# A change to a kernel

A Trainium2 kernel in Tile for eight cores. Each change is traced through the code before it is run; then its result is given, and at the end why.

## The inputs

From the reference program:

~~~python
kernel_name = 'mk_xattn_ffn_d2_seqx_r8_5a8808'
~~~

The reference program's inputs, by name, type and shape, before any split over the cores:

~~~text
x: bfloat16 [32, 128, 128]
ctx_1024: bfloat16 [32, 128, 128]
L0_xattn_W_q: bfloat16 [128, 128]
L0_xattn_W_k: bfloat16 [128, 128]
L0_xattn_W_v: bfloat16 [128, 128]
L0_xattn_W_o: bfloat16 [128, 128]
L0_ffn_norm_w: bfloat16 [128]
L0_ffn_wq: bfloat16 [128, 2048]
L0_ffn_keys: bfloat16 [8, 32, 2, 128]
L0_ffn_expert_down: bfloat16 [1024, 128]
L0_ffn_expert_up: bfloat16 [1024, 128]
L1_xattn_Wq: bfloat16 [128, 128]
L1_xattn_bq: bfloat16 [128]
L1_xattn_Wk: bfloat16 [128, 128]
L1_xattn_bk: bfloat16 [128]
L1_xattn_Wv: bfloat16 [128, 128]
L1_xattn_bv: bfloat16 [128]
L1_xattn_Wo: bfloat16 [128, 128]
L1_xattn_bo: bfloat16 [128]
L1_ffn_rhs: bfloat16 [128, 128]
~~~

## The kernel

This version passes the check below.

~~~python
import numpy as np
from ml_dtypes import bfloat16
import concourse.tile as tile
from concourse import bass, mybir
DT = mybir.dt
BF, FP, HF = DT.bfloat16, DT.float32, DT.float16
ALU = mybir.AluOpType
AF = mybir.ActivationFunctionType
AX = mybir.AxisListType.X
PSUM = bass.MemoryType.PSUM
NB = 4
STRIDE = (1, 2, 4, 8)
NK = (128, 64, 32, 16)
KOFF = (0, 128, 192, 224)
POFF = (0, 0, 64, 96)
RS8 = 1.0 / float(np.sqrt(8.0))
MAGIC = 12582912.0
BLOCK = object()
class Op:
    __slots__ = ("eng", "name", "fn", "args", "kw")
    def __init__(self, eng, name, fn, args, kw):
        self.eng, self.name, self.fn, self.args, self.kw = eng, name, fn, args, kw
class Alloc:
    __slots__ = ("tag", "make", "uses")
    def __init__(self, tag, make, uses):
        self.tag, self.make, self.uses = tag, make, uses
class Eng:
    def __init__(self, tag, real):
        self._tag, self._real = tag, real
    def __getattr__(self, name):
        fn = getattr(self._real, name)
        return lambda *a, **k: Op(self._tag, name, fn, a, k)
def _box(ap):
    dims = ap.ap
    ps = dims[0][0]
    p0, f0 = divmod(ap.offset, ps) if ps else (0, ap.offset)
    f1 = f0 + sum(st * (n - 1) for st, n in dims[1:])
    return p0, p0 + dims[0][1] - 1, f0, f1
def _cols(ap):
    n = 1
    for _, k in ap.ap[1:]:
        n *= k
    return n
class Streams:
    LAT = {"PE": 195, "ACT": 100, "DVE": 100, "POOL": 110}
    def __init__(self, avail, slots):
        self.free = {"PE": 0, "ACT": 1500, "DVE": 200, "POOL": 200}
        self.acc = {}
        self.avail = avail
        self.slots = slots
        self.owner = {}
        self.warm = False
        self.now = 0
    def aps(self, op):
        ws, rs = [], []
        first = True
        for k, a in list(enumerate(op.args)) + list(op.kw.items()):
            if hasattr(a, "dep_tracking_offset"):
                (ws if first else rs).append(a)
                first = False
        return ws, rs
    def dur(self, op, w, rs):
        n = _cols(w) if w is not None else 1
        psum = any(r.tensor.name in self.owner for r in rs)
        fp = w is not None and w.dtype == FP
        src = rs[0] if rs else None
        if op.eng == "PE":
            c = 0.52 if self.warm else 0.834
            n = _cols(rs[1]) if op.name == "matmul" else 128
            f = 1.0
            if src.dtype == FP:
                f = 4.0 if op.name == "matmul" else 2.0
            if op.name == "matmul" and src.ap[0][1] == 32:
                f = 0.55
            return max(27, n * c * f)
        if op.name == "preload_act_table_set":
            return 1283
        nin = max([n] + [_cols(r) for r in rs[:2]])
        if op.eng == "ACT":
            return nin * 0.833 + (145 if len(rs) > 1 else 60)
        if op.eng == "POOL":
            if op.name in ("memset", "tensor_copy"):
                return nin * 0.7 + 50
            if op.name == "tensor_scalar":
                return nin * 1.2 + 50
            return nin * 1.95 + 70
        if op.name == "memset":
            return nin * 0.5 + 60
        if op.name in ("max", "match_replace"):
            return _cols(rs[-1]) * 1.04 + 69
        if op.name == "scalar_tensor_tensor":
            return nin * 1.042 + 130
        if op.name == "tensor_scalar" and not psum:
            bf = w.dtype == BF and src.dtype == BF
            return nin * (0.27 if bf else 0.55) + 120
        if op.name == "tensor_copy" and w.dtype == BF:
            return nin * 0.52 + 66
        return nin * 1.042 + 69
    def ready(self, op):
        ws, rs = self.aps(op)
        t = 0
        for ap, wr in [(a, True) for a in ws] + [(a, False) for a in rs]:
            nm = ap.tensor.name
            b = _box(ap)
            t = max(t, self.avail.get(nm, 0))
            for ob, owr, end, eng in self.acc.get(nm, ()):
                if not (wr or owr):
                    continue
                if ob[1] < b[0] or b[1] < ob[0] or ob[3] < b[2] or b[3] < ob[2]:
                    continue
                if eng == op.eng:
                    lat = 0 if eng == "PE" else (130 if owr else 0)
                else:
                    lat = self.LAT[eng] + (70 if op.eng == "PE" else 0)
                t = max(t, end + lat)
        return max(t, self.free[op.eng])
    def done_at(self, tile):
        return max((a[2] for a in self.acc.get(tile.name, ()) if a[1]), default=0)
    def issue(self, op, start):
        ws, rs = self.aps(op)
        end = start + self.dur(op, ws[0] if ws else None, rs)
        self.free[op.eng] = end
        self.now = max(self.now, start)
        for ap, wr in [(a, True) for a in ws] + [(a, False) for a in rs]:
            nm = ap.tensor.name
            lst = self.acc.setdefault(nm, [])
            b = _box(ap)
            lst.append((b, wr, end, op.eng))
            if len(lst) > 64:
                del lst[0:16]
            own = self.owner.get(nm)
            if own and op.eng != "PE":
                own[1] -= 1
                if own[1] == 0:
                    self.slots[own[0]].append(end + 100)
        return op.fn(*op.args, **op.kw)
    def run(self, streams):
        live = [[pr, g, None, True, None] for pr, g in streams]
        while live:
            cands = []
            progress = False
            for st in list(live):
                if st[3]:
                    try:
                        st[2] = st[1].send(st[4])
                    except StopIteration:
                        live.remove(st)
                        progress = True
                        continue
                    st[4] = None
                    st[3] = False
                req = st[2]
                if req is BLOCK:
                    st[3] = True
                    continue
                if isinstance(req, Alloc):
                    sl = self.slots[req.tag]
                    if not sl:
                        continue
                    t = sl.pop(0)
                    tile = req.make()
                    self.owner[tile.name] = [req.tag, req.uses]
                    self.avail[tile.name] = t
                    st[3], st[4] = True, tile
                    progress = True
                    break
                t = self.ready(req)
                key = (t, st[0])
                cands.append((t, st[0], st, req.eng))
            else:
                if not cands:
                    if progress:
                        continue
                    assert not live, "streams are stuck"
                    return
                t, _, st, eng = min(cands, key=lambda c: c[0])
                t, _, st, eng = min((c for c in cands if c[3] == eng and c[0] <= t + 200), key=lambda c: c[1])
                st[4] = self.issue(st[2], t)
                st[3] = True
def input_shard_spec():
    return {
        "x": (("core_a", "core_b", "hbm"), None, None),
        "ctx_1024": (("core_a", "core_b", "hbm"), None, None),
    }
def _consts():
    i = np.arange(128)
    idm = np.eye(128, dtype=np.float32)
    sel = np.zeros((128, 1024), np.float32)
    e = np.arange(1024)
    for base in (0, 64):
        sel[base + e // 32, e] = 1.0
        sel[base + 32 + e % 32, e] = 1.0
    selA = np.zeros((128, 4, 128), np.float32)
    selB = np.zeros((128, 4, 128), np.float32)
    for g in range(4):
        selA[g, g, :] = 1.0
        for j in (1, 2, 3):
            selB[j * 4 + g, g, POFF[j]:POFF[j] + NK[j]] = 1.0
    row = np.zeros((128, 128), np.float32)
    row[0] = 1.0
    cb = np.concatenate(
        [idm, sel, selA.reshape(128, 512), selB.reshape(128, 512), row], 1
    ).astype(bfloat16)
    inv = 1.0 / 10000.0 ** (np.arange(0, 8, 2, dtype=np.float64) / 8.0)
    fr = np.outer(i, inv)
    c = np.repeat(np.cos(fr), 2, axis=1)
    s = np.repeat(np.sin(fr), 2, axis=1)
    s[:, 0::2] *= -1.0
    mask = np.zeros((128, 16), np.float32)
    mask[i, i // 8] = 1.0
    eps = np.zeros((128, 2), np.float32)
    eps[:, 0] = 1e-5
    eps[:, 1] = 1e-10
    cf = np.concatenate([idm, c, s, mask, eps, -c, -s], 1).astype(np.float32)
    return cb, cf
def kernel(tc, ins, outs):
    nc = tc.nc
    out = outs[0]
    V, S, G, T = Eng("DVE", nc.vector), Eng("ACT", nc.scalar), Eng("POOL", nc.gpsimd), Eng("PE", nc.tensor)
    cbn, cfn = _consts()
    cbd = nc.inline_tensor(cbn, name="k_cb")
    cfd = nc.inline_tensor(cfn, name="k_cf")
    from contextlib import ExitStack
    with ExitStack() as ctx:
        cp = ctx.enter_context(tc.tile_pool(name="const", bufs=1))
        wk = ctx.enter_context(tc.tile_pool(name="work", bufs=4))
        psP = ctx.enter_context(tc.tile_pool(name="psP", bufs=1, space=PSUM))
        pa = ExitStack()
        psA = pa.enter_context(tc.tile_pool(name="psA", bufs=1, space=PSUM))
        def bank(tag, dt=FP, uses=1):
            def make():
                pool = pools["B"] if tag in ("W0", "W1") else psA if tag == "X" else psP
                return pool.tile([128, 512 if dt == FP else 1024], dt, tag=tag, name=tag, bufs=BUFS.get(tag, 1))
            return Alloc(tag, make, uses)
        def tbank(dt=FP, uses=1):
            return bank("t", dt, uses)
        pools = {}
        BUFS = {"S": 3, "X": 2}
        nc.scalar.preload_act_table_set("natural_log_exp_and_others")
        x_sb = cp.tile([128, NB, 128], BF, name="x_sb")
        c_sb = cp.tile([128, NB, 128], BF, name="c_sb")
        cf = cp.tile([128, cfn.shape[1]], FP, name="cf")
        cb = cp.tile([128, cbn.shape[1]], BF, name="cb")
        w0 = cp.tile([128, 4, 128], BF, name="w0")
        w1 = cp.tile([128, 5, 128], BF, name="w1")
        wq = cp.tile([128, 2048], BF, name="wq")
        ky = cp.tile([128, 2, 2, 128], BF, name="ky")
        ed = cp.tile([128, 8, 128], BF, name="ed")
        eu = cp.tile([128, 8, 128], BF, name="eu")
        vecs = cp.tile([128, 5], BF, name="vecs")
        bo_pad = cp.tile([128, 128], BF, name="bo_pad")
        nc.sync.dma_start(out=x_sb[:], in_=ins["x"].rearrange("b t d -> t b d"))
        nc.scalar.dma_start(out=cb[:, 0:128], in_=cbd[:, 0:128])
        nc.scalar.dma_start(out=w0[:, 0, :], in_=ins["L0_xattn_W_q"][:, :])
        nc.sync.dma_start(out=c_sb[:], in_=ins["ctx_1024"].rearrange("b t d -> t b d"))
        nc.scalar.dma_start(out=cf[:], in_=cfd[:, :])
        for k, n in enumerate(("W_k", "W_v", "W_o")):
            nc.sync.dma_start(out=w0[:, k + 1, :], in_=ins["L0_xattn_" + n][:, :])
        nc.sync.dma_start(out=cb[:, 128:], in_=cbd[:, 128:])
        nc.sync.dma_start(out=wq[:], in_=ins["L0_ffn_wq"][:, :])
        nc.sync.dma_start(
            out=ky[:],
            in_=ins["L0_ffn_keys"].rearrange("(c h) k p j -> (h k) c p j", c=2),
        )
        nc.sync.dma_start(out=ed[:], in_=ins["L0_ffn_expert_down"].rearrange("(n p) d -> p n d", p=128))
        nc.sync.dma_start(out=eu[:], in_=ins["L0_ffn_expert_up"].rearrange("(n p) d -> p n d", p=128))
        for k, n in enumerate(("xattn_Wq", "xattn_Wk", "xattn_Wv", "xattn_Wo", "ffn_rhs")):
            nc.sync.dma_start(out=w1[:, k, :], in_=ins["L1_" + n][:, :])
        for k, n in enumerate(("L0_ffn_norm_w", "L1_xattn_bq", "L1_xattn_bk", "L1_xattn_bv")):
            nc.gpsimd.dma_start(out=vecs[:, k:k + 1], in_=ins[n].rearrange("(p o) -> p o", o=1))
        nc.gpsimd.memset(bo_pad[:], 0.0)
        nc.gpsimd.dma_start(out=bo_pad[0:1, :], in_=ins["L1_xattn_bo"].rearrange("(o p) -> o p", o=1))
        idb = cb[:, 0:128]
        sel = cb[:, 128:1152]
        selA = cb[:, 1152:1664].rearrange("p (g k) -> p g k", g=4)
        selB = cb[:, 1664:2176].rearrange("p (g k) -> p g k", g=4)
        onesrow = cb[:, 2176:2304]
        idf = cf[:, 0:128]
        ropeC = cf[:, 128:136]
        ropeS = cf[:, 136:144]
        hmask = cf[:, 144:160]
        eps5 = cf[:, 160:161]
        eps10 = cf[:, 161:162]
        nropeC = cf[:, 162:170]
        nropeS = cf[:, 170:178]
        lnexp, reload = [], []
        done = set()
        def after(later, earlier):
            tc.add_manual_dep(later.ins, earlier.ins.name,
                              mybir.DependencyInfo(mybir.DependencyClass.NoSync, mybir.DependencyReason.DATA),
                              reason="act table order")
        def ln_stats(src, tag):
            mv = wk.tile([128, NB, 2], FP, tag="mv" + tag, name="mv", bufs=1)
            for b in range(NB):
                st = wk.tile([128, 6], FP, tag="bnst", name="st", bufs=8)
                yield V.bn_stats(st[:], src[:, b, :])
                yield V.bn_aggr(mv[:, b, :], st[:])
            return mv
        def rsq(v, scale, bias, tag, bufs=4):
            r = wk.tile(list(v.shape), FP, tag="rs" + tag, name="r", bufs=bufs)
            i1 = yield S.activation(r[:], v, AF.Ln, bias=bias, scale=scale)
            if reload:
                after(i1, reload[-1])
            lnexp.append((yield S.activation(r[:], r[:], AF.Exp, scale=-0.5)))
            return r
        ones = cp.tile([128, 128], BF, name="ones")
        Kpad = cp.tile([128, NB, 16, 32], BF, name="Kpad")
        Qpad = cp.tile([128, NB, 16, 32], BF, name="Qpad")
        Vh = cp.tile([128, NB, 16, 9], HF, name="Vh")
        Vl = cp.tile([128, NB, 16, 9], HF, name="Vl")
        nw = cp.tile([128, 1], FP, name="nw")
        def fills():
            yield V.memset(ones[:], 1.0)
            for pad in (Qpad, Kpad):
                yield V.memset(pad[:].rearrange("p b h d -> p (b h) d")[:, :, 24:32], 0.0)
            yield V.memset(Kpad[:].rearrange("p b h d -> p (b h) d")[:, :, 24:25], 1.0)
            yield G.memset(Vh[:, :, :, 8:9], 1.0)
            yield G.memset(Vl[:, :, :, 8:9], 0.0)
            done.add("fill")
        xT = cp.tile([128, NB, 128], BF, name="xT")
        ctxT = cp.tile([128, NB, 128], BF, name="ctxT")
        wqT = cp.tile([128, 1, 128], BF, name="wqT")
        wkvT = cp.tile([128, 2, 128], BF, name="wkvT")
        woT = cp.tile([128, 1, 128], FP, name="woT")
        cs = cp.tile([128, 128], FP, name="cs")
        stats0 = {}
        def tcopy(eng, dst, src, n, ident, tag):
            p = yield bank(tag, BF)
            for k in range(n):
                yield T.transpose(p[:, k * 128:(k + 1) * 128], src(k), ident)
            yield eng(dst, p[:, 0:n * 128].rearrange("p (n t) -> p n t", n=n))
        def start_x():
            yield from tcopy(S.copy, xT[:], lambda k: x_sb[:, k, :], NB, idb, "t")
            yield from tcopy(S.copy, ctxT[:], lambda k: c_sb[:, k, :], NB, idb, "X")
            yield from tcopy(S.copy, woT[:], lambda k: w0[:, 3, :], 1, idb, "l0")
            done.add("x")
        def start_w():
            yield from tcopy(V.tensor_copy, wqT[:], lambda k: w0[:, 0, :], 1, idb, "X")
            p = yield bank("l1")
            yield T.matmul(p[:, 0:128], ones[:], wqT[:, 0, :], start=True, stop=True)
            yield S.copy(cs[:], p[:, 0:128])
            yield from tcopy(V.tensor_copy, wkvT[:], lambda k: w0[:, 1 + k, :], 2, idb, "l0")
            yield V.tensor_copy(nw[:], vecs[:, 0:1])
            done.add("w")
        def start_s():
            mv = yield from ln_stats(x_sb, "0")
            stats0["mv"] = mv
            stats0["r"] = yield from rsq(mv[:, :, 1], 1.0, eps5, "0", 1)
            done.add("s0")
        QTAG = ("t", "l1", "S", "S")
        def qkv(b0, nb=1):
            n = 16 * nb
            mv0, r0 = stats0["mv"], stats0["r"]
            pa_ = yield bank(QTAG[b0], FP, 6)
            pq, pk, pv = pa_[:, 0:128], pa_[:, 128:256], pa_[:, 256:384]
            for i in range(nb):
                yield T.matmul(pq[:, i * 128:(i + 1) * 128], xT[:, b0 + i, :], wqT[:, 0, :], start=True, stop=True)
            for i in range(nb):
                yield T.matmul(pk[:, i * 128:(i + 1) * 128], ctxT[:, b0 + i, :], wkvT[:, 0, :], start=True, stop=True)
            for i in range(nb):
                yield T.matmul(pv[:, i * 128:(i + 1) * 128], ctxT[:, b0 + i, :], wkvT[:, 1, :], start=True, stop=True)
            W_ = 128 * nb
            vh3 = Vh[:, b0:b0 + nb].rearrange("p b h d -> p (b h) d")[:, :, 0:8]
            vl3 = Vl[:, b0:b0 + nb].rearrange("p b h d -> p (b h) d")[:, :, 0:8]
            pv3 = pv[:, 0:W_].rearrange("p (n d) -> p n d", d=8)
            yield S.copy(vh3, pv3)
            u1 = wk.tile([128, n, 8], FP, tag="t1k", name="u1", bufs=2)
            u2 = wk.tile([128, n, 4, 2], FP, tag="t2k", name="u2", bufs=2)
            yield V.tensor_tensor(u1[:], pk[:, 0:W_].rearrange("p (n d) -> p n d", d=8),
                            ropeC.unsqueeze(1).to_broadcast([128, n, 8]), op=ALU.mult)
            sw = pk[:, 0:W_].rearrange("p (n k two) -> p n k two", k=4, two=2)
            sS = ropeS.rearrange("p (k two) -> p k two", two=2)
            for a in (0, 1):
                yield V.tensor_tensor(u2[:, :, :, a], sw[:, :, :, 1 - a],
                                sS[:, :, a].unsqueeze(1).to_broadcast([128, n, 4]), op=ALU.mult)
            fk = wk.tile([128, n, 8], FP, tag="ropef", name="f", bufs=4)
            yield G.tensor_tensor(fk[:], u1[:], u2[:].rearrange("p n k two -> p n (k two)"), op=ALU.add)
            t1 = wk.tile([128, nb, 16, 8], FP, tag="t1q", name="t1", bufs=2)
            t2 = wk.tile([128, nb, 16, 4, 2], FP, tag="t2q", name="t2", bufs=2)
            cC = nropeC.unsqueeze(1).to_broadcast([128, 16, 8])
            sS = nropeS.rearrange("p (k two) -> p k two", two=2)
            tt = []
            for i in range(nb):
                t = wk.tile([128, 16, 8], FP, tag="tq", name="t", bufs=4)
                yield V.scalar_tensor_tensor(t[:].rearrange("p h d -> p (h d)"), cs[:], mv0[:, b0 + i, 0:1],
                                       pq[:, i * 128:(i + 1) * 128], op0=ALU.mult, op1=ALU.subtract)
                tt.append(t)
            for i in range(nb):
                r = r0[:, b0 + i:b0 + i + 1]
                yield V.scalar_tensor_tensor(t1[:, i], tt[i][:], r, cC, op0=ALU.mult, op1=ALU.mult)
                sw = tt[i][:].rearrange("p h (k two) -> p h k two", two=2)
                for a in (0, 1):
                    yield V.scalar_tensor_tensor(t2[:, i, :, :, a], sw[:, :, :, 1 - a], r,
                                           sS[:, :, a].unsqueeze(1).to_broadcast([128, 16, 4]), op0=ALU.mult, op1=ALU.mult)
            fq = wk.tile([128, n, 8], FP, tag="ropef", name="f", bufs=4)
            yield (V if b0 < 2 else G).tensor_tensor(fq[:], t1[:].rearrange("p b h d -> p (b h) d"),
                                                t2[:].rearrange("p b h k two -> p (b h) (k two)"), op=ALU.add)
            for pad, f, lo in ((Kpad, fk, 8), (Qpad, fq, 16)):
                dst = pad[:, b0:b0 + nb].rearrange("p b h d -> p (b h) d")
                hi = dst[:, :, 0:16] if lo == 16 else dst[:, :, 0:32].rearrange("p n (a d) -> p n a d", a=2)[:, :, :, 0:8]
                if lo == 16:
                    hi = hi.rearrange("p n (a d) -> p n a d", a=2)
                yield S.copy(hi, f[:].unsqueeze(2).to_broadcast([128, n, 2, 8]))
                yield (V if b0 == 0 else G).tensor_tensor(dst[:, :, lo:lo + 8], f[:], dst[:, :, 0:8], op=ALU.subtract)
            yield V.tensor_tensor(vl3, pv3, vh3, op=ALU.subtract)
        x1 = cp.tile([128, NB, 128], FP, name="x1")
        ATAG = ("l0", "l1", "l0", "l1")
        STAG = ("X", "S", "X", "S")
        def attn0(b):
            tag = ATAG[b]
            ROWS = [slice(32 * j, 32 * j + 32) for j in range(4)]
            def tr(srcs, name):
                p = yield bank(tag, BF)
                for i, src in enumerate(srcs):
                    for g in range(4):
                        yield T.transpose(p[:, (4 * i + g) * 128:(4 * i + g + 1) * 128],
                                    src[:, b, 4 * g:4 * g + 4, :].rearrange("p h d -> p (h d)"), idb)
                n = 4 * len(srcs)
                dst = wk.tile([128, n, 128], BF, tag=name, name=name)
                yield S.copy(dst[:], p[:, 0:128 * n].rearrange("p (g t) -> p g t", g=n))
                return dst
            def scores(c, lhs, rhs):
                sc = []
                for a in (0, 1):
                    sc.append((yield bank(STAG[b])))
                for g in range(4):
                    for a in (0, 1):
                        r = ROWS[2 * c + a]
                        yield T.matmul(sc[a][:, g * 128:(g + 1) * 128], lhs[r, g, :], rhs[r, g, :], start=True, stop=True)
                return sc
            KQ = yield from tr((Kpad, Qpad), "KQ")
            KT, QT = KQ[:, 0:4, :], KQ[:, 4:8, :]
            qh = Qpad[:, b].rearrange("p (g j) d -> p j g d", j=4)
            for c in range(2):
                sc = yield from scores(c, QT, KT)
                for a in (0, 1):
                    yield V.tensor_reduce(qh[:, 2 * c + a, :, 24], sc[a][:].rearrange("p (g k) -> p g k", g=4), axis=AX, op=ALU.max, negate=True)
            QM = yield from tr((Qpad,), "QM")
            done.add("h%d" % b)
            Ps = []
            for c in range(2):
                sc = yield from scores(c, KT, QM)
                for a in (0, 1):
                    P = wk.tile([128, 4, 128], HF, tag="P0", name="P", bufs=12)
                    yield S.activation(P[:].rearrange("p g q -> p (g q)"), sc[a][:], AF.Exp, scale=RS8)
                    Ps.append(P)
            done.add("e%d" % b)
            po = yield bank(tag, FP, 2)
            po3 = po[:, 0:144].rearrange("p (h d) -> p h d", h=16)
            for j in range(4):
                for g in range(4):
                    h = 4 * g + j
                    yield T.matmul(po3[:, h, :], Ps[j][:, g, :], Vh[:, b, h, :], start=True, stop=False)
                    yield T.matmul(po3[:, h, :], Ps[j][:, g, :], Vl[:, b, h, :], start=False, stop=True)
            rin = wk.tile([128, 16], FP, tag="rin0", name="rin")
            yield V.reciprocal(rin[:], po3[:, :, 8])
            o = wk.tile([128, 16, 8], FP, tag="o", name="o")
            yield V.tensor_tensor(o[:], po3[:, :, 0:8], rin[:].unsqueeze(2).to_broadcast([128, 16, 8]), op=ALU.mult)
            p = yield bank(tag)
            yield T.transpose(p[:, 0:128], o[:].rearrange("p h d -> p (h d)"), idf)
            oT = wk.tile([128, 128], FP, tag="oT", name="oT")
            yield S.copy(oT[:], p[:, 0:128])
            p2 = yield bank(tag)
            yield T.matmul(p2[:, 0:128], oT[:], woT[:, 0, :], start=True, stop=True)
            yield V.tensor_tensor(x1[:, b, :], p2[:, 0:128], x_sb[:, b, :], op=ALU.add)
            st = wk.tile([128, 6], FP, tag="bnst", name="st", bufs=8)
            mv = wk.tile([128, 2], FP, tag="mvf", name="mv")
            yield V.bn_stats(st[:], x1[:, b, :])
            yield V.bn_aggr(mv[:], st[:])
            r = yield from rsq(mv[:, 1:2], 1.0 + 1e-5, eps10, "f", 4)
            y = wk.tile([128, 128], FP, tag="y", name="y")
            yield V.tensor_scalar(y[:], x1[:, b, :], mv[:, 0:1], r[:], op0=ALU.subtract, op1=ALU.mult)
            p = yield bank(tag, FP, 2)
            yield T.transpose(p[:, 0:128], y[:], idf)
            yield S.copy(yT[:, b, :], p[:, 0:128])
            yield S.activation(ywT[:, b, :], p[:, 0:128], AF.Copy, scale=nw[:, 0:1])
            done.add("y%d" % b)
        M = cp.tile([128, 512], FP, name="M")
        edT = cp.tile([128, 8, 128], BF, name="edT")
        def prep_m():
            kyT = cp.tile([128, 2, 2, 128], BF, name="kyT")
            p = yield tbank(BF)
            for c in range(2):
                for q in range(2):
                    yield T.transpose(p[:, (2 * c + q) * 128:(2 * c + q + 1) * 128], ky[:, c, q, :], idb)
            yield S.copy(kyT[:].rearrange("p c q j -> p (c q j)"), p[:, 0:512])
            wT = cp.tile([128, 16, 128], BF, name="wT")
            for hh in range(2):
                p = yield tbank(BF)
                for k in range(8):
                    yield T.transpose(p[:, k * 128:(k + 1) * 128], wq[:, (8 * hh + k) * 128:(8 * hh + k + 1) * 128], idb)
                yield (S.copy if hh else V.tensor_copy)(wT[:, 8 * hh:8 * hh + 8, :], p[:].rearrange("p (k d) -> p k d", k=8))
            pm = yield tbank()
            for h in range(8):
                for q in range(2):
                    yield T.matmul(pm[:, (2 * h + q) * 32:(2 * h + q + 1) * 32], wT[:, 2 * h + q, :],
                             kyT[:, h // 4, q, (h % 4) * 32:(h % 4) * 32 + 32], start=True, stop=True)
            yield V.tensor_scalar(M[:], pm[:], nw[:, 0:1], None, op0=ALU.mult)
            p = yield tbank(BF)
            for k in range(8):
                yield T.transpose(p[:, k * 128:(k + 1) * 128], ed[:, k, :], idb)
            yield S.copy(edT[:], p[:].rearrange("p (k d) -> p k d", k=8))
            done.add("M")
        wT1 = cp.tile([128, 4, 128], BF, name="wT1")
        Kbd = cp.tile([128, NB, 4, 256], BF, name="Kbd")
        VA = cp.tile([128, NB, 4, 9], BF, name="VA")
        VB = cp.tile([128, NB, 4, 27], BF, name="VB")
        qr = cp.tile([128, 128], BF, name="qr")
        rsb = cp.tile([128, 128], FP, name="rsb")
        def prep_l1():
            p = yield tbank(BF)
            for k in range(4):
                yield T.transpose(p[:, k * 128:(k + 1) * 128], w1[:, k, :], idb)
            yield S.copy(wT1[:], p[:, 0:512].rearrange("p (k d) -> p k d", k=4))
            yield G.memset(Kbd[:, :, :, 240:256], 0.0)
            pk = yield tbank()
            yield T.matmul(pk[:], wT1[:, 1, :], ctxT[:].rearrange("p b t -> p (b t)"), start=True, stop=True)
            KT1 = cp.tile([128, NB, 128], BF, name="KT1")
            yield S.activation(KT1[:].rearrange("p b t -> p (b t)"), pk[:], AF.Identity, bias=vecs[:, 2:3])
            for g in range(4):
                for j in range(4):
                    yield G.tensor_scalar(Kbd[:, :, g, KOFF[j]:KOFF[j] + NK[j]], KT1[:, :, ::STRIDE[j]],
                                    hmask[:, 4 * g + j:4 * g + j + 1], 1.0, op0=ALU.mult, op1=ALU.mult)
            cTp = cp.tile([128, NB, 128], BF, name="cTp")
            yield G.memset(cTp[:, :, 112:128], 0.0)
            for j in (1, 2, 3):
                yield G.tensor_copy(cTp[:, :, POFF[j]:POFF[j] + NK[j]], ctxT[:, :, ::STRIDE[j]])
            yield G.memset(VA[:, :, :, 8:9], 1.0)
            pv = yield tbank(FP, 4)
            for b in range(NB):
                yield T.matmul(pv[:, b * 128:(b + 1) * 128], ctxT[:, b, :], wT1[:, 2, :], start=True, stop=True)
            pv5 = pv[:].rearrange("p (b g j d) -> p b g j d", b=NB, g=4, j=4)
            for b in range(NB):
                yield S.copy(VA[:, b, :, 0:8], pv5[:, b, :, 0, :])
            yield G.memset(VB[:], 0.0)
            pv = yield tbank(FP, 3)
            for b in range(NB):
                yield T.matmul(pv[:, b * 128:(b + 1) * 128], cTp[:, b, :], wT1[:, 2, :], start=True, stop=True)
            pv5 = pv[:].rearrange("p (b g j d) -> p (b g) j d", b=NB, g=4, j=4)
            for j in (1, 2, 3):
                lo, hi = POFF[j], POFF[j] + NK[j]
                yield G.memset(VB[lo:hi, :, :, 9 * j - 1:9 * j], 1.0)
                yield S.copy(VB[lo:hi].rearrange("p b g d -> p (b g) d")[:, :, 9 * j - 9:9 * j - 1], pv5[lo:hi, :, j, :])
            p = yield tbank(BF)
            yield T.transpose(p[:, 0:128], w1[:, 4, :], idb)
            rT = cp.tile([128, 128], FP, name="rT")
            yield V.tensor_copy(rT[:], p[:, 0:128])
            am = cp.tile([128, 4], FP, name="am")
            yield V.tensor_reduce(am[:, 0:1], rT[:], axis=AX, op=ALU.max, apply_absolute_value=True)
            yield V.tensor_scalar(am[:, 1:2], am[:, 0:1], 1e-12, 1.0 / 127.0, op0=ALU.max, op1=ALU.mult)
            yield V.reciprocal(am[:, 2:3], am[:, 1:2])
            yield V.tensor_scalar(rT[:], rT[:], am[:, 2:3], 127.0, op0=ALU.mult, op1=ALU.min)
            yield V.tensor_scalar(rT[:], rT[:], -127.0, MAGIC, op0=ALU.max, op1=ALU.add)
            qT = cp.tile([128, 128], BF, name="qT")
            yield V.tensor_scalar(qT[:], rT[:], MAGIC, None, op0=ALU.subtract)
            p = yield tbank(BF)
            yield T.transpose(p[:, 0:128], qT[:], idb)
            yield S.copy(qr[:], p[:, 0:128])
            p = yield tbank()
            yield T.matmul(p[:, 0:128], am[:, 1:2].to_broadcast([128, 128]), idf, start=True, stop=True)
            yield S.copy(rsb[:], p[:, 0:128])
            done.add("l1")
        x2 = cp.tile([128, NB, 128], FP, name="x2")
        yT = cp.tile([128, NB, 128], FP, name="yT")
        ywT = cp.tile([128, NB, 128], BF, name="ywT")
        GT = cp.tile([128, NB, 8, 128], BF, name="GT")
        gel = []
        gdone = [0] * NB
        def ffn_h():
            while "M" not in done or not all("y%d" % b in done for b in range(NB)):
                yield BLOCK
            for b in range(NB):
                for c in range(2):
                    ph = yield bank("l%d" % c)
                    for k in range(4):
                        yield T.matmul(ph[:, k * 128:(k + 1) * 128], edT[:, 4 * c + k, :], ywT[:, b, :], start=True, stop=True)
                    gi = yield S.activation(GT[:, b, 4 * c:4 * c + 4].rearrange("p k t -> p (k t)"), ph[:], AF.Gelu)
                    after(gi, gel[-1] if gel else lnexp[-1])
                    gel.append(gi)
                    gdone[b] += 1
                    if (b, c) == (NB - 1, 1):
                        rl = yield S.preload_act_table_set("natural_log_exp_and_others")
                        after(rl, gel[-1])
                        reload.append(rl)
                        done.add("reload")
        r1q, wq_, fq_, pq_ = [], [], [], []
        hold = set()
        simT = [None] * NB
        nthr = [None] * NB
        def topk(b):
            pm = yield tbank(FP, 2)
            yield T.matmul(pm[:], yT[:, b, :], M[:], start=True, stop=True)
            hl = wk.tile([128, 8, 2, 64], BF, tag="hl", name="hl", bufs=2)
            pm3 = pm[:].rearrange("p (h k) -> p h k", h=8)
            yield S.copy(hl[:, :, 0, :], pm3)
            yield V.tensor_tensor(hl[:, :, 1, :], pm3, hl[:, :, 0, :], op=ALU.subtract)
            hold.add(b)
            sim = wk.tile([128, 8, 64], FP, tag="sim", name="sim", bufs=2)
            yield G.tensor_tensor(sim[:], hl[:, :, 0, :], hl[:, :, 1, :], op=ALU.add)
            p = yield tbank(BF)
            for h in range(8):
                yield T.transpose(p[:, h * 128:(h + 1) * 128], hl[:, h].rearrange("p a k -> p (a k)"), idb)
            sT = wk.tile([128, 8, 128], BF, tag="sT", name="sT")
            yield S.copy(sT[:], p[:].rearrange("p (h t) -> p h t", h=8))
            simT[b] = sT
            m8 = wk.tile([128, 8, 2, 8], FP, tag="m8", name="m8")
            rest = wk.tile([128, 8, 32], FP, tag="rest", name="rest", bufs=2)
            cand = wk.tile([128, 8, 91], FP, tag="cand", name="cand", bufs=2)
            for h in range(8):
                yield V.max(m8[:, h, 0, :], sim[:, h, 0:32])
            yield G.tensor_tensor(cand[:, :, 0:32], sim[:, :, 32:64], m8[:, :, 0, 0:1].to_broadcast([128, 8, 32]), op=ALU.add)
            for h in range(8):
                yield V.max(m8[:, h, 1, :], sim[:, h, 32:64])
            o = 64
            for i0, i1, nj in ((1, 2, 8), (2, 4, 5), (4, 5, 3), (5, 8, 2)):
                n = i1 - i0
                yield G.tensor_tensor(cand[:, :, o:o + n * nj].rearrange("p h (i j) -> p h i j", i=n),
                                m8[:, :, 0, i0:i1].unsqueeze(3).to_broadcast([128, 8, n, nj]),
                                m8[:, :, 1, 0:nj].unsqueeze(2).to_broadcast([128, 8, n, nj]), op=ALU.add)
                o += n * nj
            for h in range(8):
                yield V.match_replace(rest[:, h, :], m8[:, h, 0, :], sim[:, h, 0:32], -1e30)
            yield G.tensor_tensor(cand[:, :, 32:64], rest[:], m8[:, :, 1, 0:1].to_broadcast([128, 8, 32]), op=ALU.add)
            hold.discard(b)
            ca = wk.tile([128, 8, 8], FP, tag="ca", name="ca")
            cr = wk.tile([128, 8, 91], FP, tag="cr", name="cr", bufs=2)
            c2 = wk.tile([128, 8, 8], FP, tag="c2", name="c2")
            for h in range(8):
                yield V.max(ca[:, h, :], cand[:, h, :])
            for h in range(8):
                yield V.match_replace(cr[:, h, :], ca[:, h, :], cand[:, h, :], -1e30)
            for h in range(8):
                yield V.max(c2[:, h, :], cr[:, h, :])
            th = wk.tile([128, 2, 8], FP, tag="th", name="th")
            yield V.scalar_tensor_tensor(th[:, 0, :], ca[:, :, 0], -4e-6, c2[:, :, 7], op0=ALU.mult, op1=ALU.add)
            yield V.tensor_scalar(th[:, 0, :], th[:, 0, :], 0.0, None, op0=ALU.max)
            yield V.tensor_scalar(th[:, 1, :], th[:, 0, :], -1.0, None, op0=ALU.mult)
            nthr[b] = th
            done.add("k%d" % b)
        units = [(b, h) for b in range(NB) for h in range(8)]
        def ex_s():
            for b, h in units:
                while nthr[b] is None or len(r1q) > 1:
                    yield BLOCK
                r1 = wk.tile([128, 8, 128], BF, tag="r1", name="r1", bufs=5)
                for c in range(2):
                    sp = yield bank("S")
                    yield T.matmul(sp[:], simT[b][:, h, :], sel[:, c * 512:(c + 1) * 512], start=True, stop=True)
                    yield S.activation(r1[:, 4 * c:4 * c + 4].rearrange("p k t -> p (k t)"), sp[:], AF.Relu, bias=nthr[b][:, 1, h:h + 1])
                r1q.append((b, h, r1))
        def ex_m():
            for _ in units:
                while not r1q or len(wq_) > 4:
                    yield BLOCK
                b, h, r1 = r1q.pop(0)
                r2 = wk.tile([128, 8, 128], BF, tag="r2", name="r2", bufs=3)
                yield V.tensor_scalar(r2[:], r1[:], 0.0, nthr[b][:, 0, h:h + 1], op0=ALU.is_gt, op1=ALU.mult)
                if h < 6 and not hold and len(pq_) < 1 and sch.free["POOL"] < sch.free["DVE"] + 300:
                    pq_.append((b, h, r1, r2))
                else:
                    wq_.append((b, h, r1, 1))
                    wq_.append((b, h, r2, 1))
            done.add("m")
        def ex_p():
            while "m" not in done or pq_:
                if not pq_:
                    yield BLOCK
                    continue
                b, h, r1, r2 = pq_[0]
                rm = wk.tile([128, 8, 128], BF, tag="rm", name="rm", bufs=4)
                yield G.tensor_tensor(rm[:], r1[:], r2[:], op=ALU.add)
                pq_.pop(0)
                wq_.append((b, h, rm, 2))
        def ex_w():
            while any(x not in done for x in ("e0", "e2", "w", "x")):
                yield BLOCK
            pa.close()
            pools["B"] = ctx.enter_context(tc.tile_pool(name="psB", bufs=1, space=PSUM, reuse_waits="tile"))
            sch.slots["W0"], sch.slots["W1"] = [[t] for t in sch.slots.pop("X")]
            for b in range(NB):
                got, W = 0, []
                while got < 16:
                    while not wq_:
                        yield BLOCK
                    i = min(range(len(wq_)), key=lambda i: (wq_[i][0], sch.done_at(wq_[i][2])))
                    _, h, r, n = wq_.pop(i)
                    got += n
                    if h:
                        sch.warm = True
                    for k in range(8):
                        if len(W) <= k // 4:
                            w = yield bank("W%d" % (k // 4))
                            W.append(w[:].rearrange("p (k t) -> p k t", k=4))
                            first = True
                        else:
                            first = False
                        yield T.matmul(W[k // 4][:, k % 4, :], r[:, k, :], idb, start=first, stop=True, skip_group_check=True)
                fq_.append((b, W))
        def ex_f():
            for _ in range(NB):
                while not fq_ or gdone[fq_[0][0]] < 2:
                    yield BLOCK
                b, W = fq_.pop(0)
                gw = wk.tile([128, 8, 128], BF, tag="gw", name="gw", bufs=2)
                for c in range(2):
                    yield V.tensor_tensor(gw[:, 4 * c:4 * c + 4], W[c], GT[:, b, 4 * c:4 * c + 4], op=ALU.mult)
                p = yield tbank()
                for k in range(8):
                    yield T.matmul(p[:, 0:128], gw[:, k, :], eu[:, k, :], start=(k == 0), stop=(k == 7))
                yield V.tensor_tensor(x2[:, b, :], p[:, 0:128], x1[:, b, :], op=ALU.add)
                done.add("x2%d" % b)
        mp1 = cp.tile([128, NB, 128], BF, name="mp1")
        nc.gpsimd.memset(mp1[:], 0.0)
        res = cp.tile([128, NB, 128], BF, name="res")
        def layer1(b):
            def lb(dt=FP, uses=1):
                return bank("l%d" % (b % 2), dt, uses)
            st = wk.tile([128, 6], FP, tag="bnst", name="st", bufs=8)
            mv = wk.tile([128, 2], FP, tag="mv1", name="mv")
            yield V.bn_stats(st[:], x2[:, b, :])
            yield V.bn_aggr(mv[:], st[:])
            r = yield from rsq(mv[:, 1:2], 1.0, eps5, "1", 4)
            z = wk.tile([128, 128], BF, tag="z1", name="z")
            yield V.tensor_scalar(z[:], x2[:, b, :], mv[:, 0:1], r[:], op0=ALU.subtract, op1=ALU.mult)
            p = yield lb(BF)
            yield T.transpose(p[:, 0:128], z[:], idb)
            zT1 = wk.tile([128, 128], BF, tag="zT1", name="zT1")
            yield S.copy(zT1[:], p[:, 0:128])
            p = yield lb()
            yield T.matmul(p[:, 0:128], wT1[:, 0, :], zT1[:], start=True, stop=True)
            QT1 = wk.tile([128, 128], BF, tag="QT1", name="QT1")
            yield S.activation(QT1[:], p[:, 0:128], AF.Identity, bias=vecs[:, 1:2])
            for c in range(2):
                sc = yield lb(FP, 4)
                yield T.matmul(sc[:], QT1[:], Kbd[:, b, 2 * c:2 * c + 2, :].rearrange("p g k -> p (g k)"), start=True, stop=True)
                s3 = sc[:].rearrange("p (g k) -> p g k", g=2)
                for j in range(4):
                    yield V.tensor_reduce(mp1[:, b, 4 * j + 2 * c:4 * j + 2 * c + 2], s3[:, :, KOFF[j]:KOFF[j] + NK[j]], axis=AX, op=ALU.max, negate=True)
            p = yield lb(BF)
            yield T.transpose(p[:, 0:128], mp1[:, b, :], idb)
            mT = wk.tile([128, 128], BF, tag="mT1", name="mT")
            yield S.copy(mT[:], p[:, 0:128])
            P = wk.tile([128, 4, 2, 128], BF, tag="P1", name="P", bufs=2)
            for c in range(2):
                sc = yield lb()
                s4 = sc[:].rearrange("p (g a q) -> p g a q", g=2, a=2)
                for g in (2 * c, 2 * c + 1):
                    for a, sl in ((0, selA), (1, selB)):
                        yield T.matmul(s4[:, g % 2, a, :], Kbd[:, b, g, a * 128:(a + 1) * 128], QT1[:], start=True, stop=False)
                        yield T.matmul(s4[:, g % 2, a, :], sl[:, g, :], mT[:], start=False, stop=True)
                yield S.activation(P[:, 2 * c:2 * c + 2].rearrange("p g a q -> p (g a q)"), sc[:], AF.Exp, scale=RS8)
            po = yield lb(FP, 2)
            po3 = po[:, 0:144].rearrange("p (g d) -> p g d", g=4)
            for g in range(4):
                yield T.matmul(po3[:, g, 0:9], P[:, g, 0, :], VA[:, b, g, :], start=True, stop=True)
                yield T.matmul(po3[:, g, 9:36], P[:, g, 1, :], VB[:, b, g, :], start=True, stop=True)
            po4 = po[:, 0:144].rearrange("p (h d) -> p h d", h=16)
            rin = wk.tile([128, 16], FP, tag="rin", name="rin")
            yield V.reciprocal(rin[:], po4[:, :, 8])
            o = wk.tile([128, 16, 8], BF, tag="o1", name="o")
            yield V.tensor_tensor(o[:], po4[:, :, 0:8], rin[:].unsqueeze(2).to_broadcast([128, 16, 8]), op=ALU.mult)
            p = yield lb(BF)
            yield T.transpose(p[:, 0:128], o[:].rearrange("p h d -> p (h d)"), idb)
            oT = wk.tile([128, 128], BF, tag="oT1", name="oT")
            yield S.activation(oT[:], p[:, 0:128], AF.Identity, bias=vecs[:, 3:4])
            p2 = yield lb()
            yield T.matmul(p2[:, 0:128], oT[:], wT1[:, 3, :], start=True, stop=False)
            yield T.matmul(p2[:, 0:128], onesrow, bo_pad[:], start=False, stop=True)
            x3 = wk.tile([128, 128], FP, tag="x3", name="x3")
            yield V.tensor_tensor(x3[:], p2[:, 0:128], x2[:, b, :], op=ALU.add)
            st = wk.tile([128, 6], FP, tag="bnst", name="st", bufs=8)
            mv = wk.tile([128, 2], FP, tag="mv2", name="mv")
            yield V.bn_stats(st[:], x3[:])
            yield V.bn_aggr(mv[:], st[:])
            r = yield from rsq(mv[:, 1:2], 1.0, eps5, "2", 4)
            z = wk.tile([128, 128], FP, tag="z2", name="z")
            yield V.tensor_scalar(z[:], x3[:], mv[:, 0:1], None, op0=ALU.subtract)
            a = wk.tile([128, 4], FP, tag="a2", name="a")
            yield V.tensor_reduce(a[:, 0:1], z[:], axis=AX, op=ALU.max, apply_absolute_value=True)
            yield V.tensor_scalar(a[:, 2:3], a[:, 0:1], r[:], 1e-12, op0=ALU.mult, op1=ALU.max)
            yield V.tensor_scalar(a[:, 1:2], a[:, 2:3], 1.0 / 127.0, None, op0=ALU.mult)
            yield V.reciprocal(a[:, 3:4], a[:, 1:2])
            yield V.tensor_scalar(z[:], z[:], r[:], a[:, 3:4], op0=ALU.mult, op1=ALU.mult)
            yield V.tensor_scalar(z[:], z[:], 127.0, -127.0, op0=ALU.min, op1=ALU.max)
            q = wk.tile([128, 128], BF, tag="q2", name="q")
            yield V.tensor_scalar(q[:], z[:], MAGIC, MAGIC, op0=ALU.add, op1=ALU.subtract)
            p = yield lb(BF)
            yield T.transpose(p[:, 0:128], q[:], idb)
            qT = wk.tile([128, 128], BF, tag="qT2", name="qT")
            yield S.copy(qT[:], p[:, 0:128])
            p = yield lb()
            yield T.matmul(p[:, 0:128], qT[:], qr[:], start=True, stop=True)
            f = wk.tile([128, 128], FP, tag="f2", name="f")
            yield V.scalar_tensor_tensor(f[:], p[:, 0:128], a[:, 1:2], rsb[:], op0=ALU.mult, op1=ALU.mult)
            yield V.tensor_tensor(res[:, b, :], f[:], x3[:], op=ALU.add)
        def chain(*gs):
            for g in gs:
                yield from g
        def when(*xs):
            while not all(x in done for x in xs):
                yield BLOCK
        every = cp.tile([128, NB, 8, 128], BF, name="every")
        with tc.collective(replica_groups=[list(range(8))], shared_outs=[every[:]], sems=NB) as cc:
            def gather(b):
                cc.remote_dma_broadcast_einops(every[:, b], res[:, b, :], remote_sem=cc.sems[b], repeat="R p f -> S p R f")
                cc.wait_inc(cc.sems[b], 16, acquire=[every[:, b]])
                nc.sync.dma_start(out=out.rearrange("(r b) t d -> b t r d", r=8)[b], in_=every[:, b])
                yield from ()
            avail = {}
            for t, ns in ((x_sb, 3000), (cb, 3000), (c_sb, 4000), (cf, 3600), (w0, 4100), (wq, 8000), (ky, 8500),
                          (ed, 10000), (eu, 11300), (w1, 12100), (vecs, 6000), (bo_pad, 10000)):
                avail[t.name] = ns
            sch = Streams(avail, {"S": [0, 0, 0], "X": [0, 0], "t": [0], "l0": [0], "l1": [0]})
            E = mybir.EngineType
            with tc.manual_schedule(engines={E.PE, E.Activation, E.DVE, E.Pool}):
                sch.run([
                    (0, chain(fills())),
                    (1, start_x()),
                    (2, start_w()),
                    (3, start_s()),
                    (10, chain(when("s0", "w", "x", "fill"), qkv(0), attn0(0))),
                    (13, chain(when("s0", "w", "x", "fill"), qkv(1), attn0(1))),
                    (16, chain(when("s0", "w", "x", "fill"), qkv(2), when("h0"), attn0(2))),
                    (19, chain(when("s0", "w", "x", "fill"), qkv(3), when("h1"), attn0(3))),
                    (14, chain(when("w"), prep_m())),
                    (11, chain(when("y0", "M"), topk(0))),
                    (24, chain(when("k1", "y2"), topk(2))),
                    (23, chain(when("y1", "M", "k0"), topk(1), when("y3", "k2"), topk(3))),
                    (40, chain(when("x", "w"), prep_l1())),
                    (30, ffn_h()),
                    (12, ex_s()),
                    (4, ex_m()),
                    (22, ex_w()),
                    (50, ex_p()),
                    (9, ex_f()),
                    (7, chain(when("x20", "l1", "reload"), layer1(0), gather(0), when("x22"), layer1(2), gather(2))),
                    (8, chain(when("x21", "l1", "reload"), layer1(1), gather(1), when("x23"), layer1(3), gather(3))),
                ])
~~~

## The check

Each version is built for the chip and then run in the instruction-level simulator with its race detector on. The run must end, and the outputs must be finite and agree with the reference within bounds. A version can fail by a data race, a semaphore race, a deadlock, NaN or inf, wrong values, a read of memory that it has not written, or a refusal by the build. The simulator fills memory that was never written with NaN and refuses most reads of bytes that still belong to an earlier tile. Tile gives a tile its slot at its first write; tiles of one tag take their slots in the order in which the code first writes them, while other ready work may be reordered; a deadlock over slots is found when the kernel is built.

## Change 1, to the kernel above

~~~diff
--- before.py
+++ after.py
@@ -135,7 +135,7 @@
                     self.slots[own[0]].append(end + 100)
         return op.fn(*op.args, **op.kw)
     def run(self, streams):
-        live = [[pr, g, None, True, None] for pr, g in streams]
+        live = [[pr, g, None, True, None, None] for pr, g in streams]
         while live:
             cands = []
             progress = False
@@ -161,12 +161,16 @@
                     tile = req.make()
                     self.owner[tile.name] = [req.tag, req.uses]
                     self.avail[tile.name] = t
-                    st[3], st[4] = True, tile
+                    st[3], st[4], st[5] = True, tile, tile.name
                     progress = True
                     break
                 t = self.ready(req)
                 key = (t, st[0])
-                cands.append((t, st[0], st, req.eng))
+                pr = st[0]
+                own = self.owner.get(st[5])
+                if pr >= 20 and own and own[1] > 0 and own[0] != "W1":
+                    pr = 6 + pr / 100
+                cands.append((t, pr, st, req.eng))
             else:
                 if not cands:
                     if progress:
@@ -585,6 +589,7 @@
                         done.add("reload")
         r1q, wq_, fq_, pq_ = [], [], [], []
         hold = set()
+        alive = {"r1": 0, "r2": 0, "rm": 0}
         simT = [None] * NB
         nthr = [None] * NB
         def topk(b):
@@ -640,8 +645,9 @@
         units = [(b, h) for b in range(NB) for h in range(8)]
         def ex_s():
             for b, h in units:
-                while nthr[b] is None or len(r1q) > 1:
+                while nthr[b] is None or len(r1q) > 1 or alive["r1"] >= 5:
                     yield BLOCK
+                alive["r1"] += 1
                 r1 = wk.tile([128, 8, 128], BF, tag="r1", name="r1", bufs=5)
                 for c in range(2):
                     sp = yield bank("S")
@@ -650,27 +656,31 @@
                 r1q.append((b, h, r1))
         def ex_m():
             for _ in units:
-                while not r1q or len(wq_) > 4:
+                while not r1q or alive["r2"] >= 3:
                     yield BLOCK
+                alive["r2"] += 1
                 b, h, r1 = r1q.pop(0)
                 r2 = wk.tile([128, 8, 128], BF, tag="r2", name="r2", bufs=3)
                 yield V.tensor_scalar(r2[:], r1[:], 0.0, nthr[b][:, 0, h:h + 1], op0=ALU.is_gt, op1=ALU.mult)
                 if h < 6 and not hold and len(pq_) < 1 and sch.free["POOL"] < sch.free["DVE"] + 300:
                     pq_.append((b, h, r1, r2))
                 else:
-                    wq_.append((b, h, r1, 1))
-                    wq_.append((b, h, r2, 1))
+                    wq_.append((b, h, r1, 1, "r1"))
+                    wq_.append((b, h, r2, 1, "r2"))
             done.add("m")
         def ex_p():
             while "m" not in done or pq_:
-                if not pq_:
+                if not pq_ or alive["rm"] >= 4:
                     yield BLOCK
                     continue
+                alive["rm"] += 1
                 b, h, r1, r2 = pq_[0]
                 rm = wk.tile([128, 8, 128], BF, tag="rm", name="rm", bufs=4)
                 yield G.tensor_tensor(rm[:], r1[:], r2[:], op=ALU.add)
                 pq_.pop(0)
-                wq_.append((b, h, rm, 2))
+                alive["r1"] -= 1
+                alive["r2"] -= 1
+                wq_.append((b, h, rm, 2, "rm"))
         def ex_w():
             while any(x not in done for x in ("e0", "e2", "w", "x")):
                 yield BLOCK
@@ -683,7 +693,7 @@
                     while not wq_:
                         yield BLOCK
                     i = min(range(len(wq_)), key=lambda i: (wq_[i][0], sch.done_at(wq_[i][2])))
-                    _, h, r, n = wq_.pop(i)
+                    _, h, r, n, kind = wq_.pop(i)
                     got += n
                     if h:
                         sch.warm = True
@@ -695,6 +705,7 @@
                         else:
                             first = False
                         yield T.matmul(W[k // 4][:, k % 4, :], r[:, k, :], idb, start=first, stop=True, skip_group_check=True)
+                    alive[kind] -= 1
                 fq_.append((b, W))
         def ex_f():
             for _ in range(NB):
~~~

### Trace

1. The diff, in order.
 - `run`: each stream record gains a sixth field `st[5]`, the name of the last PSUM tile handed out by an `Alloc`.
 - `run`: a stream with priority of at least 20 whose last bank still has uses left, and is not tagged `W1`, competes at `6 + pr / 100`.
 - `alive`: a Python dictionary counting r1, r2 and rm tiles.
 - `ex_s`: blocks at 5 r1 (bufs=5).
 - `ex_m`: the limit `len(wq_) > 4` goes; it blocks at 3 r2 (bufs=3). `wq_` entries gain a kind.
 - `ex_p`: blocks at 4 rm (bufs=4) and decrements r1 and r2.
 - `ex_w`: unpacks five fields and decrements the kind after the eight matmuls.
 - No shape, semaphore, access pattern or engine instruction is new.

2. Is the new record consistent? The list has six entries, and `st[5]` starts as None, so `self.owner.get(None)` gives None and the priority is unchanged. The owner record is `[req.tag, req.uses]`, so `own[1]` and `own[0]` mean uses and tag. The candidate is still a 4-tuple, read as `c[0]`, `c[1]`, `c[3]`; both `min` calls use keys, so no generators are compared. `key` was already unused. The bookkeeping closes.

3. Which streams change rank? Priorities 22, 23, 24, 30, 40 and 50. ex_w at 22 becomes 6.22 while W0 is its last bank, and returns to 22 after taking W1. ffn_h becomes 6.30 while an l0 or l1 bank awaits its Gelu. topk and prep_l1 rise while their "t" bank awaits its readers. Rank only selects among ready requests of one engine within 200 ns; every stream still yields its own operations in program order. The dependences are tracked from the emitted accesses, and for the re-ranked streams the `done` flags and the queues keep each writer emitted ahead of its reader in another stream, so this reordering removes no wait.

4. Could the new rank put a Gelu among Ln/Exp work? ffn_h waits for all four `y%d`, which follow every layer-0 Exp and rsq. The first Gelu has `after(gi, ... lnexp[-1])`, and layer1 needs "reload", which is set after the last Gelu. The later Ln has `after(i1, reload[-1])`. The interval holds only Relu, copies and Identity, which the Trainium skill (ScalarE: Activation LUTs) describes as filler functions; relu and copy are in every set. The table order closes with the same manual edges.

5. Counts by hand, direct path. Unit (0,0): ex_s makes r1 = 1 and emits two Relus; ex_m makes r2 = 1 and emits the comparison; two entries of five fields go into `wq_`. ex_w pops one, emits k = 0..7, and `alive[kind] -= 1` follows the eighth request's issue. The second entry does likewise, leaving 0 and 0. `got` becomes 2. Eight units give 16.

6. Pool path. `pq_` receives (b, h, r1, r2); ex_p makes rm = 1, emits the add, then decrements r1 and r2 and appends kind "rm" with n = 2. All readers of that r1 (comparison, add) and r2 (add) have been emitted. ex_w later brings rm to 0. Each tile is decremented once on either path; all appends carry five fields, and `wq_[i][0]` and `wq_[i][2]` keep their positions.

7. Can slots now deadlock? At a new r2 write at most two older r2 tiles have unissued readers, so of three slots one belongs to a tile whose readers precede the write in emission. The r1 limit of 5 and the rm limit of 4 give the same. The old limit permitted `wq_` with two r2 plus one in `pq_` plus a fourth new r2, relying on a later PE or Pool reader. The new gate narrows that dependence. Should a slot be taken in rotation, a write could still wait on an older tile in `pq_`, but so could it before.

8. Can `run` reach "streams are stuck"? Suppose ex_m blocks at r2 = 3. `pq_` has at most one r2, ex_w's tile in progress at most one; a third lies in `wq_`, so ex_w has a next request unless W is unavailable. W is freed by ex_f, which needs Gelus, which need all y; attn0 uses l0, l1, X and S, none held by blocked ex_s, since Relu frees S. prep_m uses "t", freed by its own readers. Before ex_w starts, r1 can stop at 5 while attn0 goes on to set e2. That wait closes.

9. Can one pass miss a wake-up? ex_w decrements after ex_m was visited, then might BLOCK on an empty `wq_`. With `wq_` empty, r2 is at most pq 1 plus the just-freed tile, below 3 already, so ex_m was not blocked on that count. If r1 is at 5 while ex_w frees one with `wq_` nonempty, ex_w itself is a candidate unless W is unavailable. ex_p blocked at rm = 4 is visited after ex_w, and four rm cannot all be gone at once. An ex_p append after ex_w blocked needs another candidate, as ex_s, ex_m, topk or layer1 supply mid-run; units h = 6 and 7 follow the last Pool candidate h ≤ 5.

10. Could ex_w put batch b+1 into W of batch b? The pop ignores its batch and picks the smallest b in `wq_`. Mixing needs no b entry in `wq_`, a b pair still in `pq_`, and b+1 entries present. The rm gate cannot cause it: with no b entry queued, at most one older rm is in progress, so ex_p is free. For h = 5 sent to Pool, h = 6 and 7 bring r2 to 3, so the next unit waits until ex_w frees h = 6's r2. Two 396 ns comparisons and at least 8 matmuls precede it, whereas Pool was required free by `DVE + 300`. Other Pool work of topk or prep_l1 may intervene, so this is a timing margin rather than a strict bound; it existed before with a looser r2 limit.

11. PSUM use: `bank` still yields only freed slots, W0/W1 still arise when both X slots are returned after e0 and e2, and `first` still issues one start per bank. The Trainium skill (PSUM) says a start clears the bank's bits and later plain writes overwrite clear columns then add, which fits each eight-matmul round. Nothing here alters that.

12. Forecast: the counters balance and tighten slot use; the riskiest points are the batch selection in `ex_w` under a new order, held by `alive["r2"] >= 3` and the smallest-b key, and the stuck assertion, held by the counts of step 9. No certain fault is found; a pass is expected.

Verdict before the run: it passes the check (chance of passing: 77 in 100).

### Result

The version passed the check.

## Why change 1 passed

A near version deadlocked:

~~~text
concourse.bass_interp.DeadlockException: Deadlock detected!
Tile r2_1109 (needed by I-1110, InstTensorScalarPtr from kernel.py::136) is waiting for a slot of tag 'r2' (without tag= or offset=, a tile's tag is its name) of pool 'work' (bufs=3); all of that tag's slots are held by r2_1006, r2_1027, r2_1069.
If the tiles on a line above must be live at the same time, raise bufs= for their tag or give some of them another tag.
Core 0, ins I-1123, InstTensorScalarPtr from kernel.py::136 deadlocked waiting for instruction I-1110, InstTensorScalarPtr from kernel.py::136 to start in instruction I-1123
[cut]
~~~

From that version to this one (the hunks that bear on the fault; one other is left out):

~~~diff
--- before.py
+++ after.py
@@ -590,4 +590,5 @@
         r1q, wq_, fq_, pq_ = [], [], [], []
         hold = set()
+        alive = {"r1": 0, "r2": 0, "rm": 0}
         simT = [None] * NB
         nthr = [None] * NB
@@ -655,6 +657,7 @@
         def ex_m():
             for _ in units:
-                while not r1q or len(wq_) > 4:
+                while not r1q or alive["r2"] >= 3:
                     yield BLOCK
+                alive["r2"] += 1
                 b, h, r1 = r1q.pop(0)
                 r2 = wk.tile([128, 8, 128], BF, tag="r2", name="r2", bufs=3)
@@ -663,17 +666,20 @@
                     pq_.append((b, h, r1, r2))
                 else:
-                    wq_.append((b, h, r1, 1))
-                    wq_.append((b, h, r2, 1))
+                    wq_.append((b, h, r1, 1, "r1"))
+                    wq_.append((b, h, r2, 1, "r2"))
             done.add("m")
         def ex_p():
             while "m" not in done or pq_:
-                if not pq_:
+                if not pq_ or alive["rm"] >= 4:
                     yield BLOCK
                     continue
+                alive["rm"] += 1
                 b, h, r1, r2 = pq_[0]
                 rm = wk.tile([128, 8, 128], BF, tag="rm", name="rm", bufs=4)
                 yield G.tensor_tensor(rm[:], r1[:], r2[:], op=ALU.add)
                 pq_.pop(0)
-                wq_.append((b, h, rm, 2))
+                alive["r1"] -= 1
+                alive["r2"] -= 1
+                wq_.append((b, h, rm, 2, "rm"))
         def ex_w():
             while any(x not in done for x in ("e0", "e2", "w", "x")):
@@ -688,5 +694,5 @@
                         yield BLOCK
                     i = min(range(len(wq_)), key=lambda i: (wq_[i][0], sch.done_at(wq_[i][2])))
-                    _, h, r, n = wq_.pop(i)
+                    _, h, r, n, kind = wq_.pop(i)
                     got += n
                     if h:
@@ -700,4 +706,5 @@
                             first = False
                         yield T.matmul(W[k // 4][:, k % 4, :], r[:, k, :], idb, start=first, stop=True, skip_group_check=True)
+                    alive[kind] -= 1
                 fq_.append((b, W))
         def ex_f():
~~~

Most easily it could have broken at the `r2` slots (bufs=3). `ex_m` writes r2 on DVE; its last reader is a PE transposing matmul in `ex_w`, or the Pool add in `ex_p`. In the near version the gate was `len(wq_) > 4`, which counts queue entries: it misses the tile `ex_w` has already popped and the one in `pq_`. So a fourth r2 write could be emitted while three tiles still had readers to emit. The message shows that: r2_1109 waits, with r2_1006, r2_1027 and r2_1069 holding all slots, and I-1123 waits for I-1110 to start. Which reader closes the cycle is cut; likely matmuls waiting for a W bank that a later DVE operation of `ex_f` frees.

Now `alive["r2"] >= 3` blocks first, and `alive[kind] -= 1` or `alive["r2"] -= 1` follows only the issue of the last reader. So at most two earlier tiles lack readers, and the third slot's readers precede the new write in emission. The code and the message decide this, not a skill page.

The printed differences leave the near version as the starting kernel plus the new rank in `run`. The starting kernel had the same loose gate; no line bounded it, only its emission order kept it safe.

On a chip. No chip run of this version is shown, and a pass in the simulator leaves that open.

The trace in hindsight. The forecast was right. Step 7 decided it: "at most two older r2 tiles have unissued readers" closes the slot cycle, and it saw that the old limit relied on later readers; the near version's deadlock confirms that risk. One false step: step 3 lists "22, 23, 24, 30, 40 and 50" as changing rank, but 50 is `ex_p`, which never takes a bank, so `st[5]` stays None. Step 9 partly rests on a guess, that other streams "supply mid-run" a candidate. Step 10 rests on timing, not a bound. The pass settles both for the emission order that was built, and nothing beyond it.

To carry over. When a hand-written emission order is re-ranked, check each pool tag's gate: it should count tiles whose last reader has not been emitted, including those popped or held in a side queue, against `bufs`.
